# A change to a kernel

A Trainium2 kernel in raw Bass. Each change is traced through the code before it is run; then its result is given, and at the end why.

## The inputs

The reference program's inputs, by name, type and shape:

~~~text
x: float32 [4096, 128]
adj: float32 [4096, 4096]
L0_gnn_W1: float32 [64, 128]
L0_gnn_W2: float32 [64, 64]
L0_gnn_W3: float32 [64, 128]
L0_gnn_U1: float32 [2, 128, 128]
L0_gnn_U2: float32 [2, 128, 128]
L0_gnn_ln_g: float32 [128]
L0_gnn_ln_b: float32 [128]
~~~

## The kernel

This version passes the check below. Parts that the changes do not touch are left out, as marked.

~~~python
import math
from contextlib import ExitStack
import concourse.bass as bass
from concourse import mybir
FP32 = mybir.dt.float32
FP32R = mybir.dt.float32r
BF16 = mybir.dt.bfloat16
INT32 = mybir.dt.int32
ALU = mybir.AluOpType
ACT = mybir.ActivationFunctionType
AX = mybir.AxisListType
def gnn_kernel(
# ... lines 13 to 25 left out
):
    N, D = x.shape
    DA = w1.shape[0]
    STEPS = u1T.shape[1]
    P = 128
    T = N // P
    BI = adjT.shape[3]
    NB = N // BI
    TB = BI // P
    JT = N // P
    UNIT = 1024
    NU = N // UNIT
    UB = TB * NU
    MU = JT // 2
# ... lines 40 to 51 left out
    LN_EPS = 1e-5
# ... lines 53 to 61 left out
    PAIRS = NB // 2
# ... lines 63 to 70 left out
    with ctx:
# ... lines 72 to 79 left out
        cut_dram = [nc.dram_tensor(f"cut_dram{s}", [N, 1], FP32, kind="Internal").ap() for s in range(STEPS)]
# ... lines 81 to 83 left out
        xn = sb("xn", [P, T, D])
# ... lines 85 to 97 left out
        oT = sb("oT", [D, BI])
        yn = sb("yn", [P, TB, D])
        t1 = sb("t1", [P, TB, D])
        t2 = sb("t2", [P, TB, D])
# ... lines 102 to 105 left out
        u_sb = sb("u_sb", [D, 2, STEPS, D])
        gain = sb("gain", [P, D])
        shift = sb("shift", [P, D])
        ident = sb("ident", [P, P])
        ones = sb("ones", [P, P])
        before = sb("before", [P, P])
# ... lines 112 to 137 left out
        norm = sb("norm", [P, T])
# ... lines 139 to 208 left out
        parts = sb("parts", [P, TB, 6])
        moments = sb("moments", [P, TB, 2])
        nmean = sb("nmean", [P, TB])
        offset = sb("offset", [P, TB])
        var = sb("var", [P, TB])
        rstd = sb("rstd", [P, TB])
        power = sb("power", [P, TB])
# ... lines 216 to 225 left out
        ZT = TB // 2
# ... lines 227 to 235 left out
        psL = [pb(f"psL{b}", [P, UNIT]) for b in range(3)]
        psO = pb("psO", [P, BI])
        psT = pb("psT", [P, TB, D])
# ... lines 239 to 249 left out
        chain_v = sem("chain_v")
# ... lines 251 to 253 left out
        stored = sem("stored")
# ... lines 255 to 279 left out
        S = [step_sems(s) for s in range(STEPS)]
# ... lines 281 to 313 left out
        def sweep_slots():
            order = []
            for i in range(NB):
                for u in range(MU):
                    order.append(("mix", i * MU + u))
                    if i % 2 == 0 and i // 2 < PAIRS - 2 and PREP_LOGITS <= u < PREP_LOGITS + NU:
                        order.append(("tile", i // 2, u - PREP_LOGITS))
            order += [("tile", PAIRS - 2, n) for n in range(NU)]
            return {use: w for w, use in enumerate(order)}
# ... lines 323 to 328 stand in the diff
            return (1, 0, 1, 0, 0)[c]
        def sorted_views(s):
            return [flat[:, 0:TB * TOPS[s]].rearrange("p (t k) -> p t k", k=TOPS[s]) for flat in (
                top_sb, rel_prob[:, 0], rel_prob[:, 1], cum_keep[:, 0], cum_keep[:, 1])]
        def features(s):
            return xn if s == 0 else xa
        def flows(s):
            return xn if s == 0 else xf
        @block.sync
        def _(sp):
# ... lines 339 to 349 left out
            for s in range(STEPS):
                g = S[s]
                def rank_store(i):
                    sp.wait_ge(g["st_cut"], i + 1)
                    rows = bass.ds(i * TB, TB)
                    over = g["cut_late"] if s > 0 and i >= EARLY else g["cut_out"]
                    with nc.allow_non_contiguous_dma(reason="cuts go out in row order"):
                        sp.dma_start(cut_dram[s][bass.ds(i * BI, BI), :].rearrange("(t p) o -> p (t o)", p=P),
                                     ncut[:, rows]).then_inc(over, 16)
                        if s > 0:
                            sp.dma_start(ref_dram.rearrange("(p t) o -> p (t o)", p=P)[:, rows],
                                         ncut[:, rows]).then_inc(over, 16)
                        for dst, src in ((norm_dram, norm), (top_dram, top_exp)):
                            sp.dma_start(dst[s].rearrange("(p t) o -> p (t o)", p=P)[:, rows],
                                         src[:, rows]).then_inc(over, 16)
# ... lines 365 to 374 left out
                def flow_load(n):
                    if n >= RING:
                        sp.wait_ge(g["adj_used"], n - RING + 1)
                    sp.dma_start(adj_in[:, n % RING], adjT[n // PARTS, :, bass.ds(n % PARTS * JQ, JQ), :]).then_inc(g["adj_in"][n % RING], 16)
# ... lines 379 to 399 left out
                def mix_loads(i, first):
                    if not first:
                        sp.wait_ge(g["cut_used"], i)
                    rows = cut_dram[s].rearrange("n o -> o n")[:, bass.ds(i * BI, BI)]
                    sp.dma_start(cutA[DA:DA + 1, :], rows).then_inc(g["cut_in"], 16)
                    sp.dma_start(cutA[DA + 1:DA + 2, :], rows).then_inc(g["cut_in"], 16)
                    sp.dma_start(cutB[DA + 1:DA + 2, :], rows).then_inc(g["cut_in"], 16)
                if s == 0:
                    sp.wait_ge(g["h_done"], 1)
                    sp.dma_start(norm[:], norm_dram[s].rearrange("(p t) o -> p (t o)", p=P)).then_inc(g["norm_in"], 16)
                    def mix_store(i):
                        sp.wait_ge(g["m_y_sb"], i + 1)
                        sp.dma_start(xa_dram[bass.ds(i * BI, BI), :].rearrange("(t p) d -> p t d", p=P),
                                     xa[:, bass.ds(i * TB, TB), :]).then_inc(g["xa_out"], 16)
                    def natural_loads(i, first):
                        for t in range(TB):
# ... lines 416 to 418 left out
                            sp.dma_start(natural[:, t % 2], adj[bass.ds((i * TB + t) * P, P), :]).then_inc(g["nat_in"][t % 2], 16)
# ... lines 420 to 430 left out
                else:
                    sp.wait_ge(g["counted"], 1)
                    sweeps = sp.value_load(count[0:1, 0:1], min_val=1, max_val=SWEEPS)
                    def pair_loads(r, i):
                        if i % 2 == 1:
                            sp.wait_ge(g["cut_used"], r * NB + i)
                        else:
                            p = i // 2
                            sp.wait_ge(g["h_out"], r * (PT * 32) + (p + 1) * 32)
                            tiles_ = slice(p * 2 * TB, (p + 1) * 2 * TB)
# ... lines 441 to 449 stand in the diff
                        for i in range(1, NB - 1):
# ... lines 451 to 458 stand in the diff
            n = 0
            def link(ins):
                nonlocal n
                n += 1
                ins.then_inc(pool_c, 1)
                pool.wait_ge(pool_c, n)
            link(nc.gpsimd.memset(fresh[:], NONE))
            pool.sem_inc(ready, 1)
# ... lines 467 to 487 left out
            pool.sem_inc(ready, 1)
            for s in range(STEPS):
# ... lines 490 to 497 left out
                def add_self(i):
                    pool.wait_ge(g["adj_in"][i % RING], adj_loads(s, i, i))
                    pool.sem_inc(met, 1)
# ... lines 501 to 504 left out
                def add_x(i, h):
                    pool.wait_ge(g["r_zo_sb"], 2 * i + h + 1)
                    pool.sem_inc(met, 1)
                    rows = slice(i * TB + h * ZT, i * TB + (h + 1) * ZT)
                    nc.gpsimd.tensor_tensor(t2[:, 0:ZT, :], t2[:, 0:ZT, :], xn[:, rows, :], ALU.add).then_inc(g["r_zx_sb"], 1)
                def gather_tile(r, c):
                    if c >= 2:
                        pool.wait_ge(g["h_out"], r * (PT * 32) + (c if c == PT + 1 else c - 1) * 32)
                    tile_list(r, c)
                    tile_fetch(r, c)
                def tile_list(r, c):
                    st = tile_slot(c)
                    pool.dma_start(gids[:, st, :], list_dram[s][bass.ds(r * (PT * P) + c * P, P), :]).then_inc(g["h_gid"], 16)
                def tile_fetch(r, c):
                    st = tile_slot(c)
                    pool.wait_ge(g["h_gid"], r * (PT * 16) + (c + 1) * 16)
                    pool.sem_inc(met, 1)
# ... lines 522 to 569 left out
                if s == 0:
                    tiles = pool.value_load(count[0:1, 0:1], min_val=1, max_val=T)
                    def gather(n):
                        pool.dma_start(gid[:], list_dram[s][bass.ds(n * P, P), :]).then_inc(g["h_gid"], 16)
                        pool.wait_ge(g["h_gid"], n * 16 + 16)
                        pool.sem_inc(met, 1)
# ... lines 576 to 586 left out
                    def kept_copies(n):
                        pool.wait_ge(g["h_x"], n * 48 + 48)
                        pool.wait_ge(g["h_mass"], n * 16 + 16)
                        pool.sem_inc(met, 1)
# ... lines 591 to 599 left out
                    with pool.Fori(0, tiles) as c:
                        pool.wait_ge(g["h_xt"], c + 1)
                        pool.wait_ge(g["h_exp"], c * NU + NU)
                        pool.sem_inc(met, 1)
# ... lines 604 to 608 left out
                        pool.sem_inc(met, 1)
# ... lines 610 to 617 left out
                    pool.sem_inc(g["h_done"], 1)
                    add_self(NB - 1)
                else:
                    sweeps = pool.value_load(count[0:1, 0:1], min_val=1, max_val=SWEEPS)
                    def tile_store(r, c):
                        st = tile_slot(c)
                        pool.wait_ge(g["h_cut"], r * PT + c + 1)
                        pool.wait_ge(g["h_norm"], r * PT + c + 1)
                        fetched = c + 2 if c < PT else c + 1
                        pool.wait_ge(g["h_ref"], r * (PT * 48) + fetched * 48)
                        pool.sem_inc(met, 1)
# ... lines 629 to 633 left out
                            in_=hnorms[:, st:st + 1], in_offset=None, bounds_check=N - 1, oob_is_err=False).then_inc(g["h_out"], 16)
                    chain = [0]
                    def chained(ins):
                        chain[0] += 1
# ... lines 638 to 656 stand in the diff
                    with pool.Fori(0, sweeps) as r:
                        pool.sem_clear(chain_p)
                        chain[0] = 0
                        for p in range(PAIRS):
                            if p < PAIRS - 2:
                                gather_tile(r, p + 2)
                            elif p == PAIRS - 1:
                                gather_tile(r, PT + 1)
                            if p > 0:
                                scaled(r, 2 * p - 1)
# ... lines 667 to 673 stand in the diff
            nc.tensor.matmul(psQ[:, 0:DA], w1_sb[:], w2T_sb[:], start=True, stop=True).then_inc(w_ps, 1)
            pe.wait_ge(w_sb, 1)
            pe.wait_ge(ready, 2)
            for s in range(STEPS):
                g = S[s]
                xs, fs = features(s), flows(s)
                def k_unit(of, u):
                    for hb in range(2):
                        last = nc.tensor.matmul(psL[k_bank(u)][:, hb * BI:(hb + 1) * BI], wk[:],
                                                xaT[:, (2 * u + hb) * BI:(2 * u + hb + 1) * BI], start=True, stop=True)
# ... lines 684 to 711 left out
                def mix_to_rows(i):
                    pe.wait_ge(g["m_o_sb"], i + 1)
# ... lines 714 to 794 left out
                def tile_rows(r, c):
                    pe.wait_ge(g["h_x"], r * (PT * 16) + (c + 1) * 16)
                    nc.tensor.transpose(psT[:, 0, :], xgs[:, tile_slot(c), :], ident[:]).then_inc(g["h_xt"], 1)
                def tile_q(r, c):
                    pe.wait_ge(g["h_xts"], r * PT + c + 1)
                    nc.tensor.matmul(psQ[:, 0:P], wq[:], xgT[:], start=True, stop=True).then_inc(g["h_q"], 1)
                def tile_logits(r, c, n, bank):
                    if n == 0:
                        pe.wait_ge(g["h_qlo"], r * PT + c + 1)
                    for hb in range(2):
                        cc = (n * 2 + hb) * BI
                        o = psL[bank][:, hb * BI:(hb + 1) * BI]
                        nc.tensor.matmul(o, hqA, kA[:, cc:cc + BI], start=True, stop=False)
                        last = nc.tensor.matmul(o, hqB[0:DA + 2, :], kB[0:DA + 2, cc:cc + BI], start=False, stop=True)
                    last.then_inc(g["slot_full"], 1)
# ... lines 810 to 820 left out
                else:
# ... lines 822 to 824 left out
                    for n in range(NU):
                        if n >= 3:
                            pe.wait_ge(g["slot_read"], n - 2)
# ... lines 828 to 838 left out
                if s == 0:
                    tiles = pe.value_load(count[0:1, 0:1], min_val=1, max_val=T)
                    def prepare_q(n):
                        pe.wait_ge(g["h_x"], n * 48 + 48)
                        nc.tensor.transpose(psT[:, 0, :], xg[:], ident[:]).then_inc(g["h_xt"], 1)
                        pe.wait_ge(g["h_xts"], n + 1)
                        nc.tensor.matmul(psQ[:, 0:P], wq[:], oT[:, 0:P], start=True, stop=True).then_inc(g["h_q"], 1)
                        pe.wait_ge(g["h_qlo"], n + 1)
# ... lines 847 to 876 left out
                    def mix_block(i, prev, more):
# ... lines 878 to 888 left out
                        for u in range(MU):
                            logits(u)
                            if u >= LAG:
                                if u == LAG and prev is not None:
                                    pe.wait_ge(g["m_o_sb"], i)
# ... lines 894 to 910 left out
                    def weigh(i, u):
# ... lines 912 to 916 left out
                        last.then_inc(g["mixed"], 1)
# ... lines 918 to 936 left out
                    mix_back(NB - 1)
                else:
                    sweeps = pe.value_load(count[0:1, 0:1], min_val=1, max_val=SWEEPS)
                    def tile_flag(r, c):
# ... lines 941 to 947 stand in the diff
                        w = SLOT["mix", i * MU + u]
                        slot_free(r, w)
                        for hb in range(2):
                            j = 2 * u + hb
                            o = psL[w % 3][:, hb * BI:(hb + 1) * BI]
                            nc.tensor.matmul(o, kA[:, j * P:(j + 1) * P], mqA(i), start=True, stop=False)
                            last = nc.tensor.matmul(o, kB[:, j * P:(j + 1) * P], mqB(i, slice(0, DA + 2)),
                                                    start=False, stop=True)
                        last.then_inc(g["slot_full"], 1)
# ... lines 957 to 963 stand in the diff
                            last = nc.tensor.matmul(psO[:], xs[:, j, :], kept_unit(n)[:, hb * BI:(hb + 1) * BI],
# ... lines 965 to 973 stand in the diff
                        ahead = i % 2 == 0 and p < PAIRS - 2
                        pe.wait_ge(g["m_q_lo"], r * NB + i + 1)
                        for u in range(MU):
                            mix_logits(r, i, u)
                            if ahead and PREP_LOGITS <= u < PREP_LOGITS + NU:
                                w = SLOT["tile", p, u - PREP_LOGITS]
                                slot_free(r, w)
                                tile_logits(r, c, u - PREP_LOGITS, w % 3)
                            if i * MU + u >= LAG1:
                                weigh_unit(r, i * MU + u - LAG1)
                            if u == 3 and i % 2 == 1 and p < PT:
                                tile_flag(r, p + 1)
                            if u == 5 and i > 0:
                                if i % 2 == 1 and p < PT:
                                    pe.wait_ge(g["h_read"], r * PT + p + 2)
                                mix_last(r, i - 1)
                            if u == PREP_ROWS and ahead:
                                if i > 0:
                                    pe.wait_ge(g["m_z_add"], r * NB + i)
# ... lines 993 to 995 left out
                            if u == 10 and i < NB - 1:
                                if i > 0:
                                    pe.wait_ge(g["m_z_add"], r * NB + i)
                                mix_q(r, i + 1)
# ... lines 1000 to 1025 stand in the diff
            nc.scalar.copy(wq[:, 0:DA], psQ[:, 0:DA])
            nc.scalar.copy(wq[:, DA:P], psQ[:, 0:DA]).then_inc(w_sb, 1)
            for s in range(STEPS):
                g = S[s]
                top, rel, prob, cum, keep = sorted_views(s)
                def k_hi(of, u):
                    act.wait_ge(of["k_ps"], u + 1)
                    nc.scalar.copy(kA[:, u * UNIT:(u + 1) * UNIT], psL[k_bank(u)][:]).then_inc(of["k_act"], 1)
                def q_hi(ps, sb_, i, first=0, last=TB):
                    act.wait_ge(ps, i + 1)
                    nc.scalar.copy(qA[:, first * P:last * P], psQ[:, first * P:last * P]).then_inc(sb_, 1)
                def rank_o_copy(i):
                    act.wait_ge(g["adj_used"], i * PARTS + PARTS)
                    nc.scalar.copy(flowT[:, i * BI:(i + 1) * BI] if s == 0 else oT[:], psO[:]).then_inc(g["r_o_sb"], 1)
                def rows_copy(i):
                    act.wait_ge(g["r_n_ps"], i + 1)
                    nc.scalar.copy(xf[:, i * TB:(i + 1) * TB, :], psT[:]).then_inc(g["r_n_sb"], 1)
                def other_copy(i, h):
# ... lines 1044 to 1046 left out
                    nc.scalar.copy(t2[:, 0:ZT, :], z_pair[:, :, 1, :]).then_inc(g["r_zo_sb"], 1)
                def mix_o_copy(i):
                    act.wait_ge(g["mixed"], i * MU + MU)
                    nc.scalar.copy(oT[:], psO[:]).then_inc(g["m_o_sb"], 1)
                def xaT_copy(i):
                    act.wait_ge(g["m_yt_ps"], i + 1)
                    nc.scalar.copy(xaT[:, cols(i)], psQ).then_inc(g["m_yt_sb"], 1)
                def add_rows(i, n):
                    t, q = n // 4, n % 4
                    if q % 2 == 0:
                        act.wait_ge(g["nat_in"][t % 2], i * (TB * 8) + 16 * (t // 2 + 1))
                        piece = natural[:, t % 2, q * NAT:(q + 1) * NAT]
                        nc.scalar.activation(piece, piece, ACT.Copy,
                                             accum_out=rowsum[:, bass.ds(i * TB + t, 1), q]).then_inc(g["sum_act"], 1)
# ... lines 1061 to 1064 left out
                def stats_half(i):
                    act.wait_ge(g["st_half"], i + 1)
                    nc.scalar.activation(top_exp[:, i * TB:(i + 1) * TB], top_rel[:], ACT.Exp)
                    nc.scalar.activation(ehalf[:], half[:], ACT.Exp, scale=-0.5).then_inc(g["st_ehalf"], 1)
                def rank_block(i, prev, more, turn):
                    for t in range(TB):
                        for u in range(NU):
# ... lines 1072 to 1076 left out
                            nc.scalar.activation(ps[:], ps[:], ACT.Exp, bias=umax[:, bass.ds(i * UB + k, 1)],
                                                 scale=1.0, accum_out=usum[:, bass.ds(i * UB + k, 1)]).then_inc(g["r_exp_done"], 1)
# ... lines 1079 to 1093 left out
                def tile_rows_copy(r, c):
                    act.wait_ge(g["h_xt"], r * PT + c + 1)
                    nc.scalar.copy(xgT[:], psT[:, 0, :]).then_inc(g["h_xts"], 1)
                def tile_q_hi(r, c):
                    act.wait_ge(g["h_q"], r * PT + c + 1)
                    nc.scalar.copy(hqA, psQ[:, 0:P]).then_inc(g["h_qhi"], 1)
                def tile_exp(r, c, n, bank, ready_at):
                    if n == 0:
                        act.wait_ge(g["h_ref"], r * (PT * 48) + (c + 1) * 48)
                    act.wait_ge(g["slot_full"], ready_at)
                    st = tile_slot(c)
                    nc.scalar.activation(rowexp[:, st, n * UNIT:(n + 1) * UNIT], psL[bank][:], ACT.Exp,
                                         bias=hrefs[:, st:st + 1], scale=1.0,
                                         accum_out=hsum[:, st, n:n + 1]).then_inc(g["slot_read"], 1)
# ... lines 1108 to 1133 left out
                if s == 0:
                    tiles = act.value_load(count[0:1, 0:1], min_val=1, max_val=T)
                    def prepare_q(n):
                        act.wait_ge(g["h_xt"], n + 1)
                        nc.scalar.copy(oT[:, 0:P], psT[:, 0, :]).then_inc(g["h_xts"], 1)
                        act.wait_ge(g["h_q"], n + 1)
                        nc.scalar.copy(qA[:, 0:P], psQ[:, 0:P]).then_inc(g["h_qhi"], 1)
                    def prepare_exp(n):
                        act.wait_ge(g["h_x"], n * 48 + 48)
                        turn = n % 2
                        for u in range(NU):
                            act.wait_ge(g["h_l"], n * NU + u + 1)
                            nc.scalar.activation(first_exp[:, u * UNIT:(u + 1) * UNIT],
                                                 psL[u % 3][:], ACT.Exp, bias=href[:], scale=1.0,
                                                 accum_out=hsum[:, bass.ds(turn, 1), u]).then_inc(g["h_exp"], 1)
# ... lines 1149 to 1152 left out
                    with act.Fori(0, tiles) as c:
# ... lines 1154 to 1157 left out
                        nc.scalar.activation(hcut[:], hlog[:], ACT.Identity, bias=href_out[:], scale=-1.0).then_inc(g["h_cut"], 1)
                        prepare_q(c + 1)
                        prepare_exp(c + 1)
                    def mix_block(i, prev, more):
                        for u in range(MU):
# ... lines 1163 to 1165 left out
                            nc.scalar.activation(eraw[:, u % 2, :], psL[buffer(u, MU)][:], ACT.Exp).then_inc(g["m_exp_done"], 1)
# ... lines 1167 to 1178 left out
                    def mix_q_hi(i):
                        act.wait_ge(g["m_q_ps"], i + 1)
                        nc.scalar.copy(mqA(i), psQ).then_inc(g["m_q_hi"], 1)
# ... lines 1182 to 1196 left out
                else:
                    sweeps = act.value_load(count[0:1, 0:1], min_val=1, max_val=SWEEPS)
                    def tile_cut(r, c):
                        st = tile_slot(c)
                        act.wait_ge(g["h_mid"], r * PT + c + 1)
                        nc.scalar.activation(hlog[:], hmid[:], ACT.Ln).then_inc(g["h_log"], 1)
                        act.wait_ge(g["h_log"], r * PT + c + 1)
                        nc.scalar.activation(hcuts[:, st:st + 1], hlog[:], ACT.Identity, bias=hrefs[:, st:st + 1],
                                             scale=-1.0).then_inc(g["h_cut"], 1)
                    def mix_exp(r, n):
                        w = SLOT["mix", n]
                        act.wait_ge(g["slot_full"], r * SW + AHEAD + w + 1)
                        if n >= 3:
                            act.wait_ge(g["masked"], r * (NB * MU) + n - 2)
                        nc.scalar.activation(raw_unit(n), psL[w % 3][:], ACT.Exp).then_inc(g["slot_read"], 1)
                    def mix_o_copy(r, i):
                        act.wait_ge(g["mixed"], r * (NB * MU) + (i + 1) * MU)
                        nc.scalar.copy(oT[:], psO[:]).then_inc(g["m_o_sb"], 1)
                    def mix_q_hi(r, i):
# ... lines 1216 to 1225 stand in the diff
                    def sweep_block(r, i):
                        p, c = i // 2, i // 2 + 2
                        ahead = i % 2 == 0 and p < PAIRS - 2
                        for u in range(MU):
                            mix_exp(r, i * MU + u)
                            if u == 10 and i > 0:
                                centre(r, i - 1, 0)
                            if u == 15 and i > 0:
                                centre(r, i - 1, 1)
                            if ahead and PREP_LOGITS <= u < PREP_LOGITS + NU:
                                w = SLOT["tile", p, u - PREP_LOGITS]
                                tile_exp(r, c, u - PREP_LOGITS, w % 3, r * SW + AHEAD + w + 1)
                            if u == LAG1 - 1 and i > 0:
                                mix_o_copy(r, i - 1)
# ... lines 1240 to 1242 left out
                                tile_q_hi(r, c)
                            if u == 4 and i % 2 == 1 and p < PT:
                                tile_cut(r, p + 1)
                            if u == 11 and i < NB - 1:
# ... lines 1247 to 1267 stand in the diff
            sorting = [0]
            stepped = [0]
            def fresh_chain():
                dve.sem_clear(chain_v)
                linked[0] = 0
            def link(ins):
                linked[0] += 1
                ins.then_inc(chain_v, 1)
                dve.wait_ge(chain_v, linked[0])
            def arrived(sem_, value):
                dve.wait_ge(sem_, value)
                dve.sem_inc(chain_v, 1)
                linked[0] += 1
# ... lines 1281 to 1338 left out
            dve.sem_inc(stored, 16)
# ... lines 1340 to 1349 left out
            for s in range(STEPS):
# ... lines 1351 to 1397 left out
                def cut_step(i, n):
                    if n == 0:
                        dve.sem_inc(g["st_rel"], 1)
# ... lines 1401 to 1501 left out
                    v.tensor_tensor(hqB[0:DA, :], psQ[0:DA, 0:P], hqA[0:DA, :].bitcast(FP32), ALU.subtract).then_inc(g["h_qlo"], 1)
# ... lines 1503 to 1586 left out
                if s == 0:
# ... lines 1588 to 1590 left out
                        v.tensor_tensor(qB[0:DA, 0:P], psQ[0:DA, 0:P], qA[0:DA, 0:P].bitcast(FP32), ALU.subtract).then_inc(g["h_qlo"], 1)
# ... lines 1592 to 1681 left out
                    def add_rows(i, n):
                        t, q = n // 4, n % 4
                        if q % 2 == 1:
                            dve.wait_ge(g["nat_in"][t % 2], i * (TB * 8) + 16 * (t // 2 + 1))
                            v.tensor_reduce(rowsum[:, bass.ds(i * TB + t, 1), q], natural[:, t % 2, q * NAT:(q + 1) * NAT],
                                            AX.X, ALU.add).then_inc(g["sum_dve"], 1)
# ... lines 1688 to 1695 left out
                    def mix_block(i, prev, more):
                        fresh_chain()
                        for u in range(MU):
                            dve.wait_ge(g["m_exp_done"], i * MU + u + 1)
                            if not (prev is None and u < 2):
                                dve.wait_ge(g["mixed"], i * MU + u - 1)
# ... lines 1702 to 1731 left out
                else:
# ... lines 1733 to 1736 left out
                    def tile_begin(r, c, exps_at):
                        st = tile_slot(c)
                        arrived(g["slot_read"], exps_at)
                        guess(st, hsum[:, st, :], htops[:, st:st + 1], hmasses[:, st:st + 1], hrefs[:, st:st + 1], gids[:, st, 0:1])
# ... lines 1741 to 1762 left out
                    def tile_threshold(c):
# ... lines 1764 to 1782 left out
                        dve.sem_inc(g["h_flag"], 1)
# ... lines 1784 to 1789 left out
                    def tile_settle(r, c):
# ... lines 1791 to 1793 left out
                        dve.sem_inc(g["h_read"], 1)
# ... lines 1795 to 1809 left out
                        dve.sem_inc(g["h_mid"], 1)
                        link(v.reciprocal(hkept[:], hkept[:]))
                        link(v.tensor_tensor(hnorms[:, st:st + 1], hmid[:], hkept[:], ALU.mult))
                        dve.sem_inc(g["h_norm"], 1)
# ... lines 1814 to 1816 left out
                    def cut_rows(r, i):
                        if i % 2 == 0:
                            dve.wait_ge(g["norm_in"], r * (PAIRS * 16) + (i // 2 + 1) * 16)
# ... lines 1820 to 1823 left out
                        dve.sem_inc(g["cut_used"], 1)
                        dve.sem_inc(g["m_q_lo"], 1)
                    def mask(r, n):
                        dve.wait_ge(g["slot_read"], r * SW + AHEAD + SLOT["mix", n] + 1)
                        if n >= 3:
                            dve.wait_ge(g["mixed"], r * (NB * MU) + n - 2)
                        v.scalar_tensor_tensor(out=kept_unit(n), in0=raw_unit(n), scalar=1.0, in1=raw_unit(n),
                                               op0=ALU.is_ge, op1=ALU.mult).then_inc(g["masked"], 1)
                    def spread(rows):
                        for t in range(TB):
                            last = v.bn_stats(parts[:, t, :], rows[:, t, :])
                        link(last)
                        for t in range(TB):
                            last = v.bn_aggr(moments[:, t, :], parts[:, t, :])
                        link(last)
# ... lines 1839 to 1856 stand in the diff
                            if n % 2 == 1:
                                narrow(tile_slot(c), n // 2)
                        if n in (4, 6):
                            part_sum(c, (n - 4) // 2, ALU.is_lt)
# ... lines 1861 to 1877 left out
                    def sweep_block(r, i):
                        p = i // 2
                        for u in range(MU):
# ... lines 1881 to 1896 left out
                            if p < PAIRS - 2:
                                if k == BEGIN_AT:
                                    tile_begin(r, p + 2, r * SW + AHEAD + SLOT["tile", p, NU - 1] + 1)
# ... lines 1900 to 1905 left out
                    tile_begin(0, 0, NU)
                    for n in range(12):
                        search_step(0, 0, n)
                        if n == 1:
                            z_rows(NB - 1, 0)
                        if n == 3:
# ... lines 1912 to 1931 stand in the diff
    import concourse.bacc as bacc
    from concourse.bass_utils import run_bass_kernel_spmd
    n, d = x.shape
    arrays = {
# ... lines 1936 to 1938 left out
        "adjT": adj.reshape(n // BI, BI, n // 128, 128).transpose(0, 3, 2, 1),
# ... lines 1940 to 1957 left out
~~~

## The check

Each version is built for the chip and then run in the instruction-level simulator with its race detector on. The run must end, and the outputs must be finite and agree with the reference within bounds. A version can fail by a data race, a semaphore race, a deadlock, NaN or inf, wrong values, a read of memory that it has not written, or a refusal by the build. The simulator fills memory that was never written with NaN and refuses most reads of bytes that still belong to an earlier tile.

## Change 1, to the kernel above

~~~diff
--- before.py
+++ after.py
@@ -323,6 +323,10 @@
         SLOT = sweep_slots()
         SW, AHEAD = len(SLOT), 2 * NU
         PT = PAIRS - 1
+        PIECES = NB + 1
+        NORMS = 2 * PIECES
+        LAST = [slice(h * ZT, (h + 1) * ZT) for h in range(2)]
+        last_ps = (psT[:, 0:ZT, :], psL[0][:, 0:ZT * D].rearrange("p (t d) -> p t d", d=D))
         def prepared_in(p):
             return p + 2 if p < PAIRS - 2 else PT + 1
         def tile_slot(c):
@@ -441,9 +445,13 @@
                             sp.dma_start(norm[:, tiles_], norm_dram[s].rearrange("(p t) o -> p (t o)", p=P)[:, tiles_]).then_inc(g["norm_in"], 16)
                         mix_loads(i, True)
                     def result_store(r, i):
-                        sp.wait_ge(g["res_sb"], r * NB + i + 1)
+                        sp.wait_ge(g["res_sb"], r * PIECES + i + 1)
                         sp.dma_start(out[i * BI:(i + 1) * BI, :].rearrange("(t p) d -> p t d", p=P),
                                      t1[:]).then_inc(stored, 16)
+                    def last_store(r, h):
+                        sp.wait_ge(g["res_sb"], r * PIECES + NB + h)
+                        rows = bass.ds((NB - 1) * BI + h * (BI // 2), BI // 2)
+                        sp.dma_start(out[rows, :].rearrange("(t p) d -> p t d", p=P), t1[:, LAST[h], :]).then_inc(stored, 16)
                     with sp.Fori(0, sweeps) as r:
                         pair_loads(r, 0)
                         pair_loads(r, 1)
@@ -451,8 +459,9 @@
                             pair_loads(r, i + 1)
                             result_store(r, i - 1)
                         result_store(r, NB - 2)
-                        result_store(r, NB - 1)
-                        sp.wait_ge(stored, r * (16 * NB) + 16 * NB + 16)
+                        last_store(r, 0)
+                        last_store(r, 1)
+                        sp.wait_ge(stored, r * (16 * PIECES) + 16 * PIECES + 16)
                         sp.sem_inc(met, 1)
         @block.gpsimd
         def _(pool):
@@ -638,19 +647,23 @@
                         ins.then_inc(chain_p, 1)
                         pool.wait_ge(chain_p, chain[0])
                     def spread_of(r, i, ln):
-                        pool.wait_ge(g["var_sb"], r * (NB * 2) + i * 2 + ln + 1)
+                        pool.wait_ge(g["var_sb"], r * NORMS + i * 2 + ln + 1)
                         chained(nc.gpsimd.tensor_tensor(rstd[:], var[:], power[:], ALU.pow))
                         nc.gpsimd.tensor_tensor(offset[:], nmean[:], rstd[:], ALU.mult).then_inc(g["rstd_sb"], 1)
+                    def last_spread_of(r, ln, h):
+                        pool.wait_ge(g["var_sb"], r * NORMS + (NB - 1) * 2 + ln * 2 + h + 1)
+                        chained(nc.gpsimd.tensor_tensor(rstd[:, LAST[h]], var[:, LAST[h]], power[:, LAST[h]], ALU.pow))
+                        nc.gpsimd.tensor_tensor(offset[:, LAST[h]], nmean[:, LAST[h]], rstd[:, LAST[h]],
+                                                ALU.mult).then_inc(g["rstd_sb"], 1)
                     def add_rows(r, i):
-                        pool.wait_ge(g["centred"], r * NB + i + 1)
+                        pool.wait_ge(g["centred"], r * PIECES + i + 1)
                         pool.sem_inc(met, 1)
                         chained(nc.gpsimd.tensor_tensor(t1[:], t1[:], gain[:].unsqueeze(1).to_broadcast([P, TB, D]), ALU.mult))
                         chained(nc.gpsimd.tensor_tensor(t1[:], t1[:], shift[:].unsqueeze(1).to_broadcast([P, TB, D]), ALU.add))
                         nc.gpsimd.tensor_tensor(t1[:], t1[:], xn[:, i * TB:(i + 1) * TB, :], ALU.add).then_inc(g["normed"], 1)
                     def scaled(r, i):
                         spread_of(r, i, 0)
-                        if i < NB - 1:
-                            add_rows(r, i)
+                        add_rows(r, i)
                         spread_of(r, i, 1)
                     gather_tile(0, 1)
                     tile_store(0, 0)
@@ -667,7 +680,9 @@
                             if p < PT:
                                 tile_store(r, p + 1)
                             scaled(r, 2 * p)
-                        scaled(r, NB - 1)
+                        for ln in range(2):
+                            last_spread_of(r, ln, 0)
+                            last_spread_of(r, ln, 1)
         @block.tensor
         def _(pe):
             pe.wait_ge(loaded_first, 16 * LOADS_FIRST)
@@ -941,7 +956,7 @@
                         pe.wait_ge(g["h_flag"], r * PT + c + 1)
                         nc.tensor.matmul(psS[:, 0:1], ones[:], hflag[:], start=True, stop=True).then_inc(g["h_flags"], 1)
                     def slot_free(r, w):
-                        pe.wait_ge(g["slot_read"], r * SW + AHEAD + max(w - 2, 0))
+                        pe.wait_ge(g["slot_read"], r * SW + AHEAD + w - 2)
                     def mix_q(r, i):
                         nc.tensor.matmul(psQ, wq[:], xaT[:, cols(i)], start=True, stop=True).then_inc(g["m_q_ps"], 1)
                     def mix_logits(r, i, u):
@@ -957,7 +972,7 @@
                     def weigh_unit(r, n):
                         i, u = n // MU, n % MU
                         if u == 0 and i > 0:
-                            pe.wait_ge(g["m_o_sb"], r * NB + i)
+                            pe.wait_ge(g["m_o_sb"], r * PIECES + i)
                         pe.wait_ge(g["masked"], r * (NB * MU) + n + 1)
                         for hb in range(2):
                             j = 2 * u + hb
@@ -965,9 +980,15 @@
                                                     start=(j == 0), stop=(j == JT - 1))
                         last.then_inc(g["mixed"], 1)
                     def mix_last(r, i):
-                        pe.wait_ge(g["m_o_sb"], r * NB + i + 1)
+                        pe.wait_ge(g["m_o_sb"], r * PIECES + i + 1)
                         for t in range(TB):
                             last = nc.tensor.matmul(psT[:, t, :], oT[:, t * P:(t + 1) * P], u_sb[:, 1, s, :], start=True, stop=True)
+                        last.then_inc(g["m_z_ps"], 1)
+                    def mix_last_half(r, h):
+                        pe.wait_ge(g["m_o_sb"], r * PIECES + NB + h)
+                        for e in range(ZT):
+                            t = h * ZT + e
+                            last = nc.tensor.matmul(last_ps[h][:, e, :], oT[:, t * P:(t + 1) * P], u_sb[:, 1, s, :], start=True, stop=True)
                         last.then_inc(g["m_z_ps"], 1)
                     def sweep_block(r, i):
                         p, c = i // 2, i // 2 + 2
@@ -1000,26 +1021,24 @@
                     pe.wait_ge(g["r_z_sb"], 2 * NB)
                     tile_rows(0, 1)
                     tile_q(0, 1)
-                    for n in range(NU):
-                        pe.wait_ge(g["slot_read"], NU + n - 2)
-                        tile_logits(0, 1, n, (NU + n) % 3)
+                    pe.wait_ge(g["h_qlo"], 2)
                     tile_flag(0, 0)
                     with pe.Fori(0, sweeps) as r:
                         pe.wait_ge(g["h_qlo"], r * PT + 2)
                         pe.wait_ge(g["h_read"], r * PT + 1)
                         mix_q(r, 0)
+                        for n in range(NU):
+                            pe.wait_ge(g["slot_read"], r * SW + NU + max(n - 2, 0))
+                            tile_logits(r, 1, n, (n + 2) % 3)
                         for i in range(NB):
                             sweep_block(r, i)
                         for u in range(MU - LAG1, MU):
                             weigh_unit(r, (NB - 1) * MU + u)
-                        mix_last(r, NB - 1)
+                        mix_last_half(r, 0)
+                        mix_last_half(r, 1)
                         pe.wait_ge(g["m_z_add"], r * NB + NB)
                         tile_rows(r, PT + 1)
                         tile_q(r, PT + 1)
-                        for n in range(NU):
-                            w = SLOT["tile", PAIRS - 2, n]
-                            slot_free(r, w)
-                            tile_logits(r, PT + 1, n, w % 3)
         @block.scalar
         def _(act):
             act.wait_ge(w_ps, 1)
@@ -1216,10 +1235,22 @@
                         act.wait_ge(g["m_q_ps"], r * NB + i + 1)
                         nc.scalar.copy(mqA(i), psQ).then_inc(g["m_q_hi"], 1)
                     def centre(r, i, ln):
-                        act.wait_ge(g["rstd_sb"], r * (NB * 2) + i * 2 + ln + 1)
+                        act.wait_ge(g["rstd_sb"], r * NORMS + i * 2 + ln + 1)
                         if ln == 0:
-                            act.wait_ge(stored, r * (NB * 16) + i * 16 + 16)
+                            act.wait_ge(stored, r * (PIECES * 16) + i * 16 + 16)
                         for t in range(TB):
+                            last = nc.scalar.activation(t1[:, t, :], (yn if ln == 0 else t1)[:, t, :], ACT.Identity,
+                                                        bias=offset[:, t:t + 1], scale=rstd[:, t:t + 1])
+                        last.then_inc(g["centred"] if ln == 0 else g["res_sb"], 1)
+                    def last_o_copy(r, h):
+                        act.wait_ge(g["mixed"], r * (NB * MU) + NB * MU)
+                        c = slice(h * (BI // 2), (h + 1) * (BI // 2))
+                        nc.scalar.copy(oT[:, c], psO[:, c]).then_inc(g["m_o_sb"], 1)
+                    def last_centre(r, ln, h):
+                        act.wait_ge(g["rstd_sb"], r * NORMS + (NB - 1) * 2 + ln * 2 + h + 1)
+                        if ln == 0:
+                            act.wait_ge(stored, r * (PIECES * 16) + (NB - 1) * 16 + 16)
+                        for t in range(h * ZT, (h + 1) * ZT):
                             last = nc.scalar.activation(t1[:, t, :], (yn if ln == 0 else t1)[:, t, :], ACT.Identity,
                                                         bias=offset[:, t:t + 1], scale=rstd[:, t:t + 1])
                         last.then_inc(g["centred"] if ln == 0 else g["res_sb"], 1)
@@ -1247,21 +1278,21 @@
                                 mix_q_hi(r, i + 1)
                     tile_rows_copy(0, 1)
                     tile_q_hi(0, 1)
-                    for n in range(NU):
-                        tile_exp(0, 1, n, (NU + n) % 3, NU + n + 1)
                     tile_cut(0, 0)
                     with act.Fori(0, sweeps) as r:
                         mix_q_hi(r, 0)
+                        for n in range(NU):
+                            tile_exp(r, 1, n, (n + 2) % 3, r * SW + NU + n + 1)
                         for i in range(NB):
                             sweep_block(r, i)
-                        mix_o_copy(r, NB - 1)
+                        last_o_copy(r, 0)
+                        last_o_copy(r, 1)
+                        last_centre(r, 0, 0)
+                        last_centre(r, 0, 1)
                         tile_rows_copy(r, PT + 1)
                         tile_q_hi(r, PT + 1)
-                        centre(r, NB - 1, 0)
-                        for n in range(NU):
-                            w = SLOT["tile", PAIRS - 2, n]
-                            tile_exp(r, PT + 1, n, w % 3, r * SW + AHEAD + w + 1)
-                        centre(r, NB - 1, 1)
+                        last_centre(r, 1, 0)
+                        last_centre(r, 1, 1)
         @block.vector
         def _(dve):
             linked = [0]
@@ -1839,18 +1870,37 @@
                         v.tensor_scalar(nmean[:], moments[:, :, 0], -1.0, None, ALU.mult)
                         v.tensor_scalar(var[:], moments[:, :, 1], LN_EPS, None, ALU.add).then_inc(g["var_sb"], 1)
                     def z_add(r, i):
-                        arrived(g["m_z_ps"], r * NB + i + 1)
+                        arrived(g["m_z_ps"], r * PIECES + i + 1)
                         link(v.tensor_tensor(t2[:], psT[:], bc(norm[:, i * TB:(i + 1) * TB], D), ALU.mult))
                         dve.sem_inc(g["m_z_add"], 1)
                         link(v.tensor_tensor(yn[:], t2[:], z[:, i * TB:(i + 1) * TB, :], ALU.add))
                     def normed_spread(r, i):
                         arrived(g["normed"], r * (NB - 1) + i + 1)
                         spread(t1)
-                    def last_rows(r):
-                        arrived(g["centred"], r * NB + NB)
-                        link(v.tensor_tensor(t1[:], t1[:], gain[:].unsqueeze(1).to_broadcast([P, TB, D]), ALU.mult))
-                        link(v.tensor_tensor(t1[:], t1[:], shift[:].unsqueeze(1).to_broadcast([P, TB, D]), ALU.add))
-                        link(v.tensor_tensor(t1[:], t1[:], xn[:, (NB - 1) * TB:NB * TB, :], ALU.add))
+                    def last_spread(rows, h):
+                        for t in range(h * ZT, (h + 1) * ZT):
+                            last = v.bn_stats(parts[:, t, :], rows[:, t, :])
+                        link(last)
+                        for t in range(h * ZT, (h + 1) * ZT):
+                            last = v.bn_aggr(moments[:, t, :], parts[:, t, :])
+                        link(last)
+                        v.tensor_scalar(nmean[:, LAST[h]], moments[:, LAST[h], 0], -1.0, None, ALU.mult)
+                        v.tensor_scalar(var[:, LAST[h]], moments[:, LAST[h], 1], LN_EPS, None, ALU.add).then_inc(g["var_sb"], 1)
+                    def last_z(r, h):
+                        rows = slice((NB - 1) * TB + h * ZT, (NB - 1) * TB + (h + 1) * ZT)
+                        arrived(g["m_z_ps"], r * PIECES + NB + h)
+                        link(v.tensor_tensor(t2[:, LAST[h], :], last_ps[h],
+                                             norm[:, rows].unsqueeze(2).to_broadcast([P, ZT, D]), ALU.mult))
+                        if h == 1:
+                            dve.sem_inc(g["m_z_add"], 1)
+                        link(v.tensor_tensor(yn[:, LAST[h], :], t2[:, LAST[h], :], z[:, rows, :], ALU.add))
+                    def last_rows(r, h):
+                        rows = slice((NB - 1) * TB + h * ZT, (NB - 1) * TB + (h + 1) * ZT)
+                        half_ = t1[:, LAST[h], :]
+                        arrived(g["centred"], r * PIECES + NB + h)
+                        link(v.tensor_tensor(half_, half_, gain[:].unsqueeze(1).to_broadcast([P, ZT, D]), ALU.mult))
+                        link(v.tensor_tensor(half_, half_, shift[:].unsqueeze(1).to_broadcast([P, ZT, D]), ALU.add))
+                        link(v.tensor_tensor(half_, half_, xn[:, rows, :], ALU.add))
                     def search_step(r, c, n):
                         if n < 4:
                             part_sum(c, n % 2, ALU.is_lt)
@@ -1912,20 +1962,21 @@
                             z_rows(NB - 1, 1)
                         if n == 8:
                             tile_q_lo(0, 1)
-                    tile_begin(0, 1, 2 * NU)
                     sweeps = dve.value_load(count[0:1, 0:1], min_val=1, max_val=SWEEPS)
                     with dve.Fori(0, sweeps) as r:
                         fresh_chain()
                         mix_q_lo(r, 0)
                         cut_rows(r, 0)
+                        tile_begin(r, 1, r * SW + 2 * NU)
                         for i in range(NB):
                             sweep_block(r, i)
-                        z_add(r, NB - 1)
-                        spread(yn)
+                        for h in range(2):
+                            last_z(r, h)
+                            last_spread(yn, h)
+                        for h in range(2):
+                            last_rows(r, h)
+                            last_spread(t1, h)
                         tile_q_lo(r, PT + 1)
-                        last_rows(r)
-                        spread(t1)
-                        tile_begin(r, PT + 1, r * SW + AHEAD + SLOT["tile", PAIRS - 2, NU - 1] + 1)
 BI = 512
 def kernel(x, adj, L0_gnn_W1, L0_gnn_W2, L0_gnn_W3, L0_gnn_U1, L0_gnn_U2, L0_gnn_ln_g, L0_gnn_ln_b):
     import numpy as np
~~~

### Trace

1. Hunks in order.
 - Names: `PIECES`, `NORMS`, `LAST`, and `last_ps` (half of `psT`, and the first `ZT*D` columns of `psL[0]`).
 - Sync: `res_sb` and `stored` on base `PIECES`; the last block goes out in two stores.
 - Pool: `var_sb` on base `NORMS`, `centred` on `PIECES`; `last_spread_of` per half; the condition in `scaled` goes.
 - PE: `slot_free` loses `max`; `m_o_sb` on `PIECES`; `mix_last_half` is added; tile 1 logits move from before the loop and from its end to its head, on banks `(n + 2) % 3`.
 - ACT: `last_o_copy` and `last_centre`; tile 1 exps move likewise.
 - DVE: `last_spread`, `last_z`, `last_rows` per half; `tile_begin` moves to the loop head.

2. Sizes. `(1, 0, 1, 0, 0)[c]` covers c = 0..4. With c reaching PT+1, PT = 3, PAIRS = 4, NB = 8, N = 4096, NU = 4, TB = 4, ZT = 2, MU = 16. So PIECES = 9 and NORMS = 18. Tiles 1 and 4 both sit in slot 0, and tile 4 of one sweep is tile 1 of the next.

3. Slot counts. `order` holds 128 mix, 8 tile and 4 closing entries, so SW = 140 and AHEAD = 8. Before the loop only tile 0 now adds to `slot_full` and `slot_read`, giving 4. Each sweep adds 4 (tile 1) + 128 + 8 = 140. The first mix exp waits for `slot_full` 140r+8+0+1 = 9 at r=0: 4+4+1, exact. The last mix use has w = 135 and count 140r+144, which is 4 + 140(r+1), where the next sweep starts. `tile_exp` waits for 140r+4+n+1, and `tile_begin(r, 1, r * SW + 2 * NU)` for 140r+8, the fourth exp. All agree.

4. Does removing `max` let a logit overwrite an unread bank? Tile 1 uses banks 2, 0, 1, 2. Mix w=0 takes bank 0 and waits for 140r+6, so exps n=0,1 are read; n=1 had bank 0. w=1 takes bank 1 and waits for 7, covering n=2. w=2 takes bank 2 and waits for 8, covering n=3. For tile 1 itself n=0..2 wait for 140r+4, every earlier read, and n=3 waits for 5, the read of n=0 in bank 2. The rotation closes.

5. Is `psL[0]` free for `mix_last_half(r, 1)`? It follows `m_o_sb` 9r+9. `last_o_copy` waits for `mixed` 128r+128, each weigh waits for `masked`, and each mask for `slot_read`, up to the final 140r+144. All exps are therefore complete. The half takes 256 fp32 if D is 128, inside one bank. Its reader is `last_z(r, 1)`, whose multiply is linked before `dve.sem_inc(g["m_z_add"], 1)`. PE waits for `m_z_add` 8r+8 before `tile_rows`, and hence before the next sweep's logits in bank 0. This closes.

6. Could PE write a bank while DVE reads it? Half 0 is in `psT` and half 1 in `psL[0]`, so DVE reading half 0 beside PE writing half 1 touches separate banks. ACT copies `psO` half 1 while PE writes `psT`: also separate. The Trainium skill's PSUM page requires a guard by bank and quadrant, not by address, and this layout meets it. `tile_rows` reuses `psT` only after `m_z_add`, and DVE's half 0 multiply is linked before that.

7. `psL` takes six banks, `psO` and `psT` one each, so `psQ` and `psS` must alias something; the definitions are left out. If they share `psT`, `mix_q(r, 0)` waits for `h_qlo` 3r+2 and `h_read` 3r+1, behind both DVE readers. The first, pre-loop, case has `pe.wait_ge(g["h_qlo"], 2)` before `tile_flag(0, 0)`, so tile 1's q is read before the flag is written. In the tail, `mix_q` of block 7 was consumed before block 7's `m_q_lo`.

8. `m_o_sb`: seven copies, then two, nine a sweep. `weigh_unit` waits for 9r+i, `mix_last` for 9r+i+1 (i up to 6), and the halves for 9r+8 and 9r+9. `m_z_ps` gives the same series, and `z_add`, `last_z` match. `m_z_add` remains eight a sweep because only h==1 increments it.

9. `var_sb` and `rstd_sb`: 14 from blocks 0..6, then waits at 18r+15, 16, 17, 18. DVE produces yn half 0, yn half 1, t1 half 0, t1 half 1; Pool and ACT consume in that order. `centred` is 7+2, waits 9r+8 and 9r+9. `scaled` is called for i = 0..6 only, so `normed` keeps seven per sweep, matching `r * (NB - 1)`.

10. Can DVE overwrite `var`/`nmean` half 0 before Pool reads them? `last_spread(t1, 0)` comes after `centred` 9r+8, which follows ACT's wait on `rstd_sb` 18r+15, raised by Pool's last read. Pool's rewrite of `rstd`/`offset` half 0 needs `var_sb` 18r+17, after `centred` 9r+8, so ACT has finished with them. Half 1 repeats this one count later. Other columns are byte-disjoint. Inside Pool, `chained` waits between pow and multiply.

11. `t1`: ACT's first write of the last block waits for `stored` 144r+128, the initial 16 plus seven stores. DVE's three in-place steps are linked. ACT's second normalisation of half h follows its `var_sb`, after `bn_stats` read it. The stores wait for `res_sb` 9r+8 and 9r+9. Two stores then share `stored`; could a partial sum pass a wait? The DMA page warns about intermediate values. Only the total 144r+160 is awaited by SP; the next sweep's first `centre` waits for the same total. Both need every increment, so this closes. The two destination ranges of 256 rows are disjoint, each with t = 2.

12. Deadlock at the tail? ACT runs o-copies, first centres, `tile_rows_copy`, `tile_q_hi`, second centres. PE's `tile_rows` needs `m_z_add`, set before DVE waits for any `centred`, and `h_x` 48r+80, from Pool's p=3 gather that precedes its last spreads. `tile_q` needs the ACT copy. DVE's `tile_q_lo` comes after its last spread and blocks nobody until the next head. No cycle.

13. Loop head: PE runs `mix_q`, then tile 1 logits; ACT `mix_q_hi`, then exps; DVE `mix_q_lo`, `cut_rows`, `tile_begin`. Exps wait only for `slot_full` and `h_ref` 144r+96 (tiles 0 and 1, or the previous tile 4). Logits need no mask. DVE raises `m_q_lo` before `tile_begin`, so no engine waits backwards.

14. Does the later `tile_begin` read overwritten slot 0 data? Slot 0 is next refilled by `gather_tile(r, 3)`, waiting for `h_out` 96r+64, after tile 1's own store. `rowexp` slot 0 is written after PE's `m_z_add` wait, behind tile 3's search in the DVE queue. `hqA` is next rewritten for tile 2, after a PE matmul that follows tile 1's logits.

15. `oT` halves: cols 0..255 serve t=0,1 and 256..511 serve t=2,3. Previous readers finished, since `mix_last(6)` precedes the later matmuls behind `mixed`. Could `fresh_chain` clear against a loose increment? `tile_q_lo`'s first lines are left out; any increment it makes through `arrived` is issued by the same DVE sequencer ahead of the clear, and only that engine is seen waiting on `chain_v`.

16. Operands: `last_z` has one PSUM input; Pool touches only SBUF tiles; PE writes fp32 to PSUM. Every new name is defined before use.

17. No fault found. The riskiest new access is half 1 of the last block in `psL[0]`, held by the wait for `m_z_add` at `r * NB + NB` ahead of the next logits. What remains is unseen aliasing of `psQ`/`psS` and the left-out DVE helpers. The forecast is that the version passes.

Verdict before the run: it passes the check (chance of passing: 88 in 100).

### Result

The version passed the check. It also gave the right result on a Trainium2 chip.

## Why change 1 passed

A near version failed with a data race:

~~~text
PsumBankConflict: PSUM bank conflict (core 0): DVE READ(psT) and the earlier PE WRITE(psT) both use PSUM bank 7, partitions 0-31, and nothing orders them: the earlier instruction is PE instruction #3490 and engine DVE is only synchronized with PE instructions through #3488.
Prior Instruction I-6236 :  PE Matmult out=[dt.float32@psT_set+384:[[512, 128], [1, 128]]] in=[dt.float32@u_sb_set+384:[[512, 128], [1, 128]], dt.float32@oT_set+384:[[512, 128], [1, 128]]] start_tensor_calc=True stop_tensor_calc=True tile_size=(128, 128) tile_position=(0, 0)  update:S[m_z_ps1]++1
[cut]
~~~

From that version to this one:

~~~diff
--- before.py
+++ after.py
@@ -327,4 +327,5 @@
         NORMS = 2 * PIECES
         LAST = [slice(h * ZT, (h + 1) * ZT) for h in range(2)]
+        last_ps = (psT[:, 0:ZT, :], psL[0][:, 0:ZT * D].rearrange("p (t d) -> p t d", d=D))
         def prepared_in(p):
             return p + 2 if p < PAIRS - 2 else PT + 1
@@ -986,6 +987,7 @@
                     def mix_last_half(r, h):
                         pe.wait_ge(g["m_o_sb"], r * PIECES + NB + h)
-                        for t in range(h * ZT, (h + 1) * ZT):
-                            last = nc.tensor.matmul(psT[:, t, :], oT[:, t * P:(t + 1) * P], u_sb[:, 1, s, :], start=True, stop=True)
+                        for e in range(ZT):
+                            t = h * ZT + e
+                            last = nc.tensor.matmul(last_ps[h][:, e, :], oT[:, t * P:(t + 1) * P], u_sb[:, 1, s, :], start=True, stop=True)
                         last.then_inc(g["m_z_ps"], 1)
                     def sweep_block(r, i):
@@ -1888,5 +1890,5 @@
                         rows = slice((NB - 1) * TB + h * ZT, (NB - 1) * TB + (h + 1) * ZT)
                         arrived(g["m_z_ps"], r * PIECES + NB + h)
-                        link(v.tensor_tensor(t2[:, LAST[h], :], psT[:, LAST[h], :],
+                        link(v.tensor_tensor(t2[:, LAST[h], :], last_ps[h],
                                              norm[:, rows].unsqueeze(2).to_broadcast([P, ZT, D]), ALU.mult))
                         if h == 1:
~~~

The easiest place to break is the split last block: `mix_last_half(r, 1)` may write while DVE reads half 0. `arrived(g["m_z_ps"], r * PIECES + NB + h)` orders DVE only after its own half. This version keeps the halves in separate banks through `last_ps`: half 0 in `psT`, half 1 in `psL[0]`.

The near version sent both halves to `psT[:, t, :]`. Its message names DVE READ(psT) against PE #3490, which writes at `psT_set+384`. With D = 128 that is t = 3, the end of half 1. DVE is synchronized only through #3488, likely t = 1, the end of half 0. The columns are disjoint, but the bank is shared. The PSUM skill page states the rule: guard by bank and quadrant, not by address; the message applies it.

Borrowing `psL[0]` is safe. `mixed` at 128r+128 implies every earlier exp has read its slot. `pe.wait_ge(g["m_z_add"], r * NB + NB)` holds the next sweep's logits until DVE's linked multiply of half 1 is done. Before the change, `mix_last` wrote all four parts of `psT` before its single increment, so `z_add` began after them. The chip result agrees for this version; no chip run of the near version is shown.

The trace in hindsight. The forecast was right. Step 6 decided it by testing PE's half 1 against DVE's half 0 by bank; step 5 closed the reuse of `psL[0]`.

Step 14 is false in "rowexp slot 0 is written after PE's m_z_add wait": `tile_slot(3)` is 0, so the first rewrite after tile 1 is `tile_exp` for tile 3 in block 2. Its `h_ref` wait, 144r+192, guards it, because that gather follows `h_out` 96r+64, hence tile 1's store.

Step 7 rests on left-out definitions of `psQ` and `psS`, and step 15 on left-out lines of `tile_q_lo`. The pass settles both doubts for the simulator's checks; the chip run shows only a right result.

To carry over. When a block's PSUM work is split into halves so that one engine reads half 0 while TensorE writes half 1, check that the halves lie in different banks (or at least in different quadrants), and that any borrowed bank is free before the write and held until its read ends.
